# A change to a kernel

A Trainium2 kernel in raw Bass. Each change is traced through the code before it is run; then its result is given, and at the end why.

## The kernel

This version passes the check below. Parts that the changes do not touch are left out, as marked.

~~~python
from contextlib import ExitStack
import concourse.bass as bass
from concourse import mybir
F32 = mybir.dt.float32
BF16 = mybir.dt.bfloat16
I32 = mybir.dt.int32
ALU = mybir.AluOpType
ACT = mybir.ActivationFunctionType
AX_X = mybir.AxisListType.X
P = 128
ROUND = 12582912.0
def xattn_ffn_kernel(
# ... lines 13 to 16 left out
):
    B, L, D = x.shape
    T = ctx_1024.shape[1]
    KC = D // P
# ... lines 21 to 27 left out
    NLIN = L0_ffn_qweights.shape[0]
    NBLK = NLIN // 2
    GROUPS = L0_ffn_scales.shape[2]
    R = L0_ffn_lora_a.shape[1]
# ... lines 32 to 34 left out
    HID = L1_ffn_w1.shape[0]
    HC = HID // P
    SLOTS = 6
    KS = SLOTS * DH
    LN_EPS, RMS_EPS, Q_EPS = 1e-5, 1e-8, 1e-5
    NT = B * L // P
# ... lines 41 to 49 left out
    with ExitStack() as ctx:
        def alloc(stack, name, shape, dt=F32):
            return stack.enter_context(nc.sbuf_tensor(name, shape, dt))
        def sb(name, shape, dt=F32):
            return alloc(ctx, name, shape, dt)
        def sem(name):
            return ctx.enter_context(nc.semaphore(name))
        xs = sb("x_stream", [L, B, D])
# ... lines 58 to 61 left out
        woT = sb("woT", [P, KC, D])
# ... lines 63 to 66 left out
        mhalf = sb("minus_half", [P, B])
# ... lines 68 to 79 left out
        wvT0 = eb("wvT0", [P, KC, D])
        bv_bc = eb("bv_bc", [P, D])
        wk1T = eb("wk1T", [P, KC, D])
        wv1T = eb("wv1T", [P, KC, D])
        wq1T = eb("wq1T", [P, KC, D])
        wffT = eb("wffT", [P, NLIN, KC, D])
        w1T = eb("w1T", [P, KC, HID], BF16)
        w2T = eb("w2T", [P, HC, D], BF16)
        b1parts = eb("b1parts", [P, NBLK, D], BF16)
        b2col = eb("b2col", [P, NBLK, KC])
        gcol = eb("gcol", [P, NBLK, KC])
        bcol = eb("bcol", [P, NBLK, KC])
        mvx = eb("mvx", [L, B, 2])
        bst = eb("bst", [L, B, 6])
# ... lines 94 to 96 left out
        rs1 = eb("rs1", [L, B])
        nmr1 = eb("nmr1", [L, B])
# ... lines 99 to 140 left out
        on = b34("on", [L, D])
# ... lines 142 to 173 left out
        rwq1 = stage(KC * D, KC, D)
        rwkv1 = stage(2 * KC * D, 2 * KC, D)
        rwo1 = stage(KC * D, KC, D)
        rq = stage(NLIN * KC * D, NLIN, KC, D)
        rqi = rq.bitcast(I32)
        deq = stage(NLIN * KC * D, NLIN, KC, D)
        rsc = stage(NLIN * KC * GROUPS, NLIN, KC, GROUPS)
        rla = stage(NLIN * D, NLIN, D)
        rlb = stage(NLIN * KC * R, NLIN, KC, R)
        lbT = stage(NLIN * D, NLIN, D)
        rw1 = stage(HC * D, HC, D)
        rw2 = stage(KC * HID, KC, HID)
# ... lines 186 to 189 left out
        wabs = stage(2)
        wscale = stage(2)
        onesf = stage(P)
        rb1 = stage(NBLK * D, NBLK, D)
        rb1r = stage(NBLK * D, NBLK, D)
        b1p = stage(3 * NBLK * D // 2).bitcast(BF16).rearrange("p (s k d) -> p s k d", s=3, k=NBLK)
# ... lines 196 to 209 left out
        bank = ctx.enter_context(nc.psum_tensor("bank", [P, 8, 512], F32))
# ... lines 211 to 219 left out
        O1 = bank[0:L, 7, KC * L:KC * L + D]
        LIN = [banks(4 * s, 2)[0:L, :].rearrange("p (t d) -> p t d", t=GB) for s in range(2)]
        YT = [bank[:, 4 * s + 2:4 * s + 4, 0:GN] for s in range(2)]
        LINQ = [bank[:, 4 * s:4 * s + 2, 0:GN] for s in range(2)]
        A3 = [bank[:, i, 0:T] for i in range(3)]
        B3 = [bank[:, 3 + i, 0:4 * L] for i in range(3)]
        PV3 = bank[:, 6, 0:HQ * L].rearrange("p (g l) -> p g l", g=HQ)
        F3 = bank[0:L, 7, :].rearrange("p (g n) -> p g n", g=HQ)
        OT3 = bank[:, 7, 0:KC * L].rearrange("p (k l) -> p k l", k=KC)
        O3 = bank[0:L, 7, 256:256 + D]
        M3 = bank[0:6 * H, 7, 0:L // 2].bitcast(BF16)
        Y4 = [bank[:, i, 0:D] for i in range(2)]
# ... lines 232 to 244 stand in the diff
         pool_setup_steps) = sems(
            "identity_made weight_job_made weight_job_copied bk_spread deq_made abs_w_summed "
            "ternary_w_made dve_setup_steps bias_parts_made bias_parts_in_place x_stats_made "
# ... lines 248 to 254 stand in the diff
            eng.drain().then_inc(stage_done[me], 1)
            for e in ENG:
                if e != me and (e, n) != ("sp", 3):
                    eng.wait_ge(stage_done[e], n)
        ctx_in = [sem(f"ctx_in{i}") for i in range(2)]
        (attn1_inputs_turned, attn1_attended, attn1_q_made, attn1_out_made, attn1_scores_made,
# ... lines 261 to 265 left out
         attn1_x_scaled) = sems(
# ... lines 267 to 273 left out
        ffn1_row_stats, ffn1_row_roots = sem("ffn1_row_stats"), sem("ffn1_row_roots")
        k_stored = [sem(f"k_stored{i}") for i in range(2)]
        (lin_stats, mean_var_made, lin_roots, rows_normed, rows_turned, features_ready, lin1_made,
         lin2_made, residual_added, turned_back, x_after_ffn1) = [
            [sem(f"{n}_{s}") for s in "ab"] for n in (
                "lin_stats mean_var_made lin_roots rows_normed rows_turned features_ready lin1_made "
                "lin2_made residual_added turned_back x_after_ffn1").split()]
        q_row_roots, q_row_stats_kept = sem("q_row_roots"), sem("q_row_stats_kept")
        (q_rows_normed, q_rows_turned, q_features_ready, q_product_made, q_parts12_made,
         q_rest_part3_made) = sems(
            "q_rows_normed q_rows_turned q_features_ready q_product_made q_parts12_made "
            "q_rest_part3_made")
        q_stored = [sem(f"q_stored{i}") for i in range(2)]
        half_in = [[sem(f"{n}_heads_in{i}") for i in range(3)] for n in ("low", "high")]
        (ones_rows_made, max_scores_made, head_max_taken, minus_max_steps, minus_max_parts_made,
# ... lines 289 to 291 left out
         v_laid_out, x_plus_bout_made, pads_zeroed, ffn2_row_factor_steps) = sems(
# ... lines 293 to 297 left out
        (x_stored, y_stored, y_tiles_in, x_tiles_in, ternary_w_stored, ffn2_weights_in, ffn2_constants_made,
# ... lines 299 to 301 left out
         ffn2_out_made, result_made) = sems(
# ... lines 303 to 307 left out
        out_stored = [sem(f"out_stored{i}") for i in range(2)]
        def row(b):
            return bass.ds(b, 1)
        def apart(eng, passed):
            eng.sem_inc(passed, 1)
# ... lines 313 to 320 left out
        def over_batches(eng, step, tail=0):
            step(0, 0, 0)
            step(1, 1, 0)
            with eng.Fori(0, (B - 2 - tail) // 2) as i:
                step(2 * i + 2, 0, i + 1)
                step(2 * i + 3, 1, i + 1)
            for b in range(B - tail, B):
                step(b, b % 2, b // 2)
# ... lines 329 to 337 left out
        def over_tiles(eng, step, head, tail):
            for i in range(head):
                step(i, i % 2, i // 2)
            with eng.Fori(0, (NT - head - tail) // 2) as i:
                step(2 * i + head, 0, i + head // 2)
                step(2 * i + head + 1, 1, i + head // 2)
            for i in range(NT - tail, NT):
                step(i, i % 2, i // 2)
        block = ctx.enter_context(nc.Block())
        @block.sync
        def _(sp):
            def attn_w(dst, w):
                sp.dma_start(dst, w.rearrange("(k p) d -> p k d", p=P)).then_inc(attn1_w_loaded, 16)
            attn_w(rWq, L0_xattn_Wq)
            attn_w(rWk, L0_xattn_Wk)
            attn_w(rWv, L0_xattn_Wv)
# ... lines 354 to 381 stand in the diff
            everywhere(bout_bc[:, :], L1_xattn_b_out, D)
            everywhere(asc[:, :], L1_ffn_act_scale, 1)
            everywhere(abi[:, :], L1_ffn_act_bias, 1)
            def load_ctx(b, par, n):
                if not isinstance(b, int) or b >= 2:
                    sp.wait_ge(attn1_attended, b - 1)
                sp.dma_start(cnat[par][:, :, :],
# ... lines 389 to 394 stand in the diff
            sp.wait_ge(bias_parts_in_place, 48)
            stage_end(sp, "sp", 1)
            sp.dma_start(wd[0], w1T[:, :, :].rearrange("p k n -> p (k n)")).then_inc(ternary_w_stored, 16)
# ... lines 398 to 423 left out
            sp.sem_inc(stage_done["sp"], 1)
# ... lines 425 to 427 left out
            def load_half(b, par, half):
                heads = slice(half * H8, (half + 1) * H8)
                at_row = 0
                for part, reps in ((0, 3), (1, 2), (2, 1)):
                    n = reps * DH
                    one = kd[row(b), part, :, heads].rearrange("o d h t -> (o d) (h t)")
                    sp.dma_start(ks[par][at_row:at_row + n, half * H8 * T:(half + 1) * H8 * T],
                                 one.unsqueeze(1).broadcast_to([DH, reps, H8 * T])).then_inc(half_in[half][par], 16)
                    parts = reps
                    sp.dma_start(qs[par][at_row:at_row + n, half * H8 * L:(half + 1) * H8 * L],
                                 qd[0:parts, row(b), half].rearrange("s o d h l -> d (s o) (h l)")).then_inc(half_in[half][par], 16)
# ... lines 439 to 444 left out
            def everywhere_late(dst, vec, n):
                sp.dma_start(dst, vec.rearrange("(a n) -> a n", a=1).broadcast_to([P, n])).then_inc(ffn2_weights_in, 16)
            def store_x(b):
# ... lines 448 to 452 left out
                sp.dma_start(xd[row(b)].rearrange("o l d -> l (o d)"),
                             xs[:, row(b), :].rearrange("p o d -> p (o d)")).then_inc(x_stored, 16)
            def store_y(b):
                sp.wait_ge(y_made, b + 1)
                apart(sp, passed_sp)
                sp.dma_start(yd[row(b)].rearrange("o l d -> l (o d)"),
                             xs[:, row(b), :].rearrange("p o d -> p (o d)")).then_inc(y_stored, 16)
# ... lines 460 to 523 left out
            for par in range(2):
                sp.wait_ge(out_stored[par], 16 * (NT // 2))
        @block.gpsimd
        def _(pool):
            pool.memset(ident[:, :], 0.0).then_inc(pool_setup_steps, 1)
            pool.memset(onesf, 1.0).then_inc(pool_setup_steps, 1)
            pool.memset(ones3[:, :], 0.0).then_inc(pool_setup_steps, 1)
            pool.memset(epsc[:, :], LN_EPS)
            pool.memset(eps4[:, 0:1], LN_EPS)
            pool.memset(eps4[:, 1:2], RMS_EPS)
            pool.memset(mhalf[:, :], -0.5).then_inc(pool_setup_steps, 1)
            pool.wait_ge(pool_setup_steps, 4)
            pool.memset(ones3[0:3, :], 1.0)
            pool.affine_select(out=ident[:, :], in_=ident[:, :], compare_op=ALU.not_equal, fill=1.0,
# ... lines 538 to 552 stand in the diff
                if not isinstance(b, int) or b >= 2:
                    pool.wait_ge(row_term_raw, b - 1)
                    pool.wait_ge(attn1_inputs_turned, b - 1)
                    pool.wait_ge(x_after_attn1, b - 1)
                pool.tensor_tensor(xr[:, :], xs[:, row(b), :].rearrange("p o d -> p (o d)"),
                                   rs1[:, row(b)].broadcast_to([L, D]), ALU.mult).then_inc(attn1_x_scaled, 1)
                pool.wait_ge(attn1_x_scaled, b + 1)
                pool.tensor_tensor(xn[par][:, :], xr[:, :], nmr1[:, row(b)].broadcast_to([L, D]),
                                   ALU.add).then_inc(attn1_x_normed, 1)
                pool.tensor_tensor(xbv[par][:, :], xs[:, row(b), :].rearrange("p o d -> p (o d)"),
                                   bv_bc[0:L, :], ALU.add).then_inc(x_plus_bv_made, 1)
# ... lines 564 to 567 left out
            def split_k(b, par, n):
                pool.wait_ge(k_rest_made, b + 1)
                apart(pool, passed_pool)
                pool.tensor_copy(kp[par][:, 1], kr[:, :, :]).then_inc(k_part2_made, 1)
                pool.wait_ge(k_part2_made, b + 1)
                pool.tensor_tensor(kp[par][:, 2], kr[:, :, :], kp[par][:, 1], ALU.subtract).then_inc(k_part3_made, 1)
            def root2(b):
                pool.wait_ge(ffn1_row_stats, 3 * b + 3)
                pool.tensor_tensor(nmr1[:, row(b)], mvx[:, row(b), 1], epsc[0:L, 0:1], ALU.add).then_inc(ffn1_row_roots, 1)
                pool.wait_ge(ffn1_row_roots, b + 1)
                pool.tensor_tensor(rs1[:, row(b)], nmr1[:, row(b)], mhalf[0:L, 0:1], ALU.pow)
            def step1(b, par, n):
                split_k(b, par, n)
                if not isinstance(b, int) or b < B - 2:
# ... lines 582 to 587 stand in the diff
            def root_rows(i, s):
                e = 2 * i + s
                group = bass.ds(e * GB, GB)
                pool.wait_ge(q_row_stats_kept, e + 1)
                pool.tensor_tensor(nmr1[:, group], mvx[:, group, 1], epsc[0:L, :], ALU.add).then_inc(q_row_roots, 1)
                pool.wait_ge(q_row_roots, 2 * e + 1)
                pool.tensor_tensor(rs1[:, group], nmr1[:, group], mhalf[0:L, 0:GB], ALU.pow).then_inc(q_row_roots, 1)
            def root(i, k, s):
                for half in range(2):
                    e = 2 * (3 * i + k) + half
                    two = slice(2 * half, 2 * half + 2)
                    pool.wait_ge(mean_var_made[s], 2 * (4 * i + k) + half + 1)
                    apart(pool, passed_pool)
                    pool.tensor_scalar(ve2[s][:, two], mv2[s][:, two, 1], LN_EPS, None, ALU.add).then_inc(lin_roots[s], 1)
                    pool.wait_ge(lin_roots[s], 2 * e + 1)
                    pool.tensor_tensor(rs2[s][:, two], ve2[s][:, two], mhalf[0:L, 0:2], ALU.pow).then_inc(lin_roots[s], 1)
# ... lines 604 to 617 left out
            def lay_v(b, par, n):
# ... lines 619 to 624 left out
                pool.tensor_tensor(x_row, x_row, bout_bc[0:L, :], ALU.add).then_inc(x_plus_bout_made, 1)
            def factors4(b):
                chained = [0]
                def link(ins):
                    chained[0] += 1
                    ins.then_inc(ffn2_row_factor_steps, 1)
                    pool.wait_ge(ffn2_row_factor_steps, 10 * b + chained[0])
                    apart(pool, passed_pool)
# ... lines 633 to 643 left out
            def norm_y(b):
# ... lines 645 to 647 left out
                pool.tensor_tensor(x_row, x_row, rs4[:, row(b)].broadcast_to([L, D]), ALU.mult).then_inc(ffn2_row_factor_steps, 1)
                pool.wait_ge(ffn2_row_factor_steps, 10 * b + 9)
                apart(pool, passed_pool)
                pool.tensor_tensor(x_row, x_row, rr4[:, row(b)].broadcast_to([L, D]), ALU.subtract).then_inc(ffn2_row_factor_steps, 1)
                pool.wait_ge(ffn2_row_factor_steps, 10 * b + 10)
                apart(pool, passed_pool)
                pool.tensor_tensor(x_row, x_row, n1_bc[0:L, :], ALU.mult).then_inc(y_made, 1)
            pool.tensor_tensor(k4[:, 0:1], wmean[:, 0:1], wmean[:, 0:1], ALU.mult).then_inc(ffn2_constants_made, 1)
            pool.tensor_scalar(k4[:, 1:2], wmean[:, 1:2], 1.0 / 127.0, None, ALU.mult).then_inc(ffn2_constants_made, 1)
            pool.wait_ge(ffn2_constants_made, 2)
            pool.tensor_tensor(k4[:, 0:1], k4[:, 0:1], asc[:, :], ALU.mult).then_inc(ffn2_constants_made, 1)
# ... lines 659 to 692 left out
            def weigh_h(i, par):
# ... lines 694 to 696 left out
                pool.tensor_tensor(gh[par], th[par], n2_bc, ALU.mult).then_inc(hidden_weighted, 1)
            def root_h(i, par):
                pool.wait_ge(square_sum_made, i + 1)
                apart(pool, passed_pool)
                pool.tensor_scalar(am4[par][:, 4:5], am4[par][:, 3:4], 1.0 / HID, RMS_EPS, ALU.mult, ALU.add).then_inc(hidden_root_steps, 1)
                pool.wait_ge(hidden_root_steps, 2 * i + 1)
                pool.tensor_tensor(am4[par][:, 5:6], am4[par][:, 4:5], mhalf[:, 0:1], ALU.pow).then_inc(hidden_root_steps, 1)
# ... lines 704 to 709 left out
        def _(act):
            job = [0]
            def leave(dst, src, bias=None):
                act.wait_ge(weight_job_made, job[0] + 1)
                if bias is None:
                    act.activation(dst, src, ACT.Copy).then_inc(weight_job_copied, 1)
                else:
                    act.activation(dst, src, ACT.Copy, bias=bias).then_inc(weight_job_copied, 1)
                job[0] += 1
            def jb():
                return bank[:, job[0] % 8, :]
            leave(Aqk[:, :, :], jb().rearrange("p (k d) -> p k d", k=KC))
# ... lines 722 to 740 stand in the diff
            for c in range(0, HC, 2):
                leave(w2T[:, c:c + 2, :], jb().rearrange("p (k d) -> p k d", k=2), bias=-ROUND)
            stage_end(act, "act", 1)
# ... lines 744 to 746 left out
            def step1(b, par, n):
                act.wait_ge(attn1_inputs_turned, b + 1)
                act.activation(ctxT[:, 1, :], KT1[:, 1, :], ACT.Copy).then_inc(ctxT_half1_ready, 1)
                if not isinstance(b, int) or b >= 1:
                    att_out(b - 1, 1 - par)
                act.wait_ge(attn1_exp_bias_made, b + 1)
                act.activation(pr[:, :], S1, ACT.Exp, bias=ebias[:, :], accum_out=psum_row[:, :]).then_inc(attn1_probs_made, 1)
                act.wait_ge(next_k_made, b + 1)
                if not isinstance(b, int) or b >= 2:
                    act.wait_ge(k_stored[par], 96 * n)
                act.activation(kp[par][:, 0], KT1, ACT.Copy).then_inc(k_part1_made, 1)
                act.wait_ge(next_v_made, b + 1)
                act.activation(v_view[0:TP, row(b), :].rearrange("p o n -> p (o n)"), V1, ACT.Copy).then_inc(next_v_copied, 1)
# ... lines 760 to 828 left out
            def xq_out(i, par):
                act.wait_ge(x_int_turned, i + 1)
                act.activation(xqT, XT4[par], ACT.Copy, bias=-ROUND).then_inc(x_intT_ready, 1)
# ... lines 832 to 850 left out
                act.activation(sq4, uh[par], ACT.Square, scale=k4[:, 0:1], bias=abi[:, :],
                               accum_out=am4[par][:, 3:4]).then_inc(square_sum_made, 1)
            def hq_out(i):
# ... lines 854 to 863 stand in the diff
                    relu(i + 1, 1 - par)
                    square(i + 1, 1 - par)
            relu(0, 0)
            xq_out(1, 1)
            square(0, 0)
            over_tiles(act, step4, 4, 4)
            step4(NT, 0, NT // 2)
            step4(NT + 1, 1, NT // 2)
        @block.vector
        def _(dve):
            chain = [0]
            def link(ins):
                chain[0] += 1
                ins.then_inc(dve_setup_steps, 1)
                dve.wait_ge(dve_setup_steps, chain[0])
            dve.wait_ge(attn1_w_loaded, 80)
# ... lines 880 to 894 stand in the diff
                    last = dve.tensor_tensor(
                        deq[:, i, k].rearrange("p (g n) -> p g n", g=GROUPS),
# ... lines 897 to 907 stand in the diff
            dve.wait_ge(abs_w_mean_made, 1)
            link(dve.reciprocal(wscale, wmean[:, :]))
            for j, w in enumerate((rw1, rw2)):
# ... lines 911 to 921 stand in the diff
                dve.wait_ge(x_plus_bv_made, b + 1)
                dve.wait_ge(attn1_inverse_sum_made, b + 1)
                dve.scalar_tensor_tensor(xs[:, row(b), :].rearrange("p o d -> p (o d)"), O1, rinv[:, :],
                                         xbv[par][:, :], ALU.mult, ALU.add).then_inc(x_after_attn1, 1)
            def stats2(b):
                dve.wait_ge(x_after_attn1, b + 1)
                apart(dve, passed_dve)
                dve.bn_stats(bsx[:, :], xs[:, row(b), :].rearrange("p o d -> p (o d)")).then_inc(ffn1_row_stats, 1)
            def aggregate2(b):
                dve.wait_ge(ffn1_row_stats, 3 * b + 1)
                apart(dve, passed_dve)
                dve.bn_aggr(mvb[:, :], bsx[:, :]).then_inc(ffn1_row_stats, 1)
            def keep2(b):
                dve.wait_ge(ffn1_row_stats, 3 * b + 2)
                dve.tensor_copy(mvx[:, row(b), :].rearrange("p o d -> p (o d)"), mvb[:, :]).then_inc(ffn1_row_stats, 1)
            def step1(b, par, n):
                dve.wait_ge(attn1_inputs_turned, b + 1)
                dve.tensor_copy(xnT[:, :, :], XT1).then_inc(attn1_xnT_ready, 1)
                dve.tensor_copy(ctxT[:, 0, :], KT1[:, 0, :]).then_inc(ctxT_half0_ready, 1)
                dve.wait_ge(attn1_x_normed, b + 1)
                dve.tensor_tensor_reduce(out=junk1[:, :], in0=xn[par][:, :], in1=wr_bc[0:L, :], scale=1.0, scalar=0.0,
                                         op0=ALU.mult, op1=ALU.add, accum_out=rraw[:, :]).then_inc(row_term_raw, 1)
                dve.wait_ge(attn1_q_made, b + 1)
                for k in range(KC):
                    last = dve.tensor_scalar(qT[:, k, :], QT1[:, k, :], cq[:, k:k + 1], None, ALU.add)
                last.then_inc(attn1_q_copied, 1)
                dve.wait_ge(row_term_raw, b + 1)
                dve.tensor_scalar(rrow[:, :], rraw[:, :], bqbk[0:L, :], None, ALU.add).then_inc(row_term_made, 1)
                if not isinstance(b, int) or b >= 1:
                    x2(b - 1, 1 - par)
                dve.wait_ge(attn1_scores_made, b + 1)
                dve.tensor_reduce(negmx[:, :], S1, AX_X, ALU.max, negate=True).then_inc(attn1_max_taken, 1)
                dve.wait_ge(attn1_max_taken, b + 1)
                dve.wait_ge(row_term_made, b + 1)
                dve.tensor_tensor(nshift[:, :], negmx[:, :], rrow[:, :], ALU.subtract).then_inc(attn1_shift_made, 1)
                if not isinstance(b, int) or b >= 1:
                    stats2(b - 1)
                dve.wait_ge(attn1_shift_made, b + 1)
                dve.tensor_tensor(ebias[:, :], nshift[:, :], rrow[:, :], ALU.add).then_inc(attn1_exp_bias_made, 1)
                dve.wait_ge(attn1_probs_made, b + 1)
                dve.reciprocal(rinv[:, :], psum_row[:, :]).then_inc(attn1_inverse_sum_made, 1)
                dve.wait_ge(k_part1_made, b + 1)
                if not isinstance(b, int) or b >= 1:
                    dve.wait_ge(k_part3_made, b)
                dve.tensor_tensor(kr[:, :, :], KT1, kp[par][:, 0], ALU.subtract).then_inc(k_rest_made, 1)
                if not isinstance(b, int) or b >= 1:
                    aggregate2(b - 1)
                dve.wait_ge(attn1_probs_turned, b + 1)
# ... lines 970 to 976 stand in the diff
            keep2(B - 1)
            stage_end(dve, "dve", 2)
            def aggregate(e, s, half):
                for t in range(2 * half, 2 * half + 2):
                    dve.wait_ge(lin_stats[s], 4 * e + t + 1)
                    apart(dve, passed_dve)
                    last = dve.bn_aggr(mv2[s][:, t, :], bs2[s][:, t, :])
                last.then_inc(mean_var_made[s], 1)
            def norm_group(s, first):
                for t in range(GB):
                    b = first + t
                    last = dve.tensor_scalar(yn[s][:, t, :], xs[:, row(b), :].rearrange("p o d -> p (o d)"),
# ... lines 989 to 995 left out
            def stats_lin(i, k, s):
                for half in range(2):
                    dve.wait_ge(lin1_made[s], 4 * (3 * i + k) + 2 * half + 2)
                    for t in range(2 * half, 2 * half + 2):
                        dve.bn_stats(bs2[s][:, t, :], LIN[s][:, t, :]).then_inc(lin_stats[s], 1)
                    aggregate(4 * i + k, s, half)
            def norm_lin(i, k, s):
                for half in range(2):
                    dve.wait_ge(mean_var_made[s], 2 * (4 * i + k) + half + 1)
                    dve.wait_ge(lin_roots[s], 2 * (2 * (3 * i + k) + half) + 2)
# ... lines 1006 to 1018 left out
            def x3(i, s):
                group = xs[:, bass.ds((2 * i + s) * GB, GB), :]
                dve.wait_ge(turned_back[s], i + 1)
                dve.tensor_tensor(group, LIN[s], group, ALU.add).then_inc(x_after_ffn1[s], 1)
            def keep(i, s):
                dve.wait_ge(x_after_ffn1[s], i + 1)
                apart(dve, passed_dve)
                for t in range(GB):
                    dve.bn_stats(bs2[s][:, t, :], xs[:, row((2 * i + s) * GB + t), :].rearrange("p o d -> p (o d)")).then_inc(lin_stats[s], 1)
# ... lines 1028 to 1030 left out
                dve.tensor_copy(mvx[:, bass.ds((2 * i + s) * GB, GB), :], mv2[s][:, :, :]).then_inc(q_row_stats_kept, 1)
# ... lines 1032 to 1101 left out
            def x4(b):
# ... lines 1103 to 1105 left out
                dve.tensor_tensor(x_row, O3, x_row, ALU.add).then_inc(x_after_attn2, 1)
            def stats4(b):
                dve.wait_ge(x_after_attn2, b + 1)
                apart(dve, passed_dve)
                dve.bn_stats(bs3[:, :], xs[:, row(b), :].rearrange("p o d -> p (o d)")).then_inc(ffn2_row_stats, 1)
            def aggregate4(b):
                dve.wait_ge(ffn2_row_stats, 3 * b + 1)
                apart(dve, passed_dve)
                dve.bn_aggr(mv3[:, :], bs3[:, :]).then_inc(ffn2_row_stats, 1)
# ... lines 1115 to 1146 left out
            def factor_x(i, par):
# ... lines 1148 to 1150 left out
                dve.tensor_scalar(am4[par][:, 8:9], am4[par][:, 0:1], Q_EPS, 1.0 / 127.0, ALU.max, ALU.mult).then_inc(x_factor_steps, 1)
# ... lines 1152 to 1154 left out
            def round_x(i, par):
                dve.wait_ge(x_factor_steps, 3 * i + 3)
                if not isinstance(i, int) or i >= 2:
                    dve.wait_ge(x_int_turned, i - 1)
                dve.tensor_scalar(xq4[par], yt4[:, row(i), :].rearrange("p o d -> p (o d)"), am4[par][:, 1:2], ROUND,
                                  ALU.mult, ALU.add).then_inc(x_rounded, 1)
            def activate(i, par):
                dve.wait_ge(squares_made, i + 1)
                dve.tensor_scalar(th[par], uh[par], k4[:, 0:1], abi[:, :],
                                  ALU.mult, ALU.add).then_inc(activation_made, 1)
# ... lines 1165 to 1167 left out
            def factor_h(i, par):
# ... lines 1169 to 1171 left out
                dve.tensor_scalar(a[:, 10:11], a[:, 9:10], a[:, 5:6], Q_EPS, ALU.mult, ALU.max).then_inc(hidden_factor_steps, 1)
# ... lines 1173 to 1175 left out
            def scale_h(i, par):
                a = am4[par]
                dve.wait_ge(hidden_factor_steps, 4 * i + 3)
                dve.tensor_scalar(a[:, 6:7], a[:, 12:13], a[:, 5:6], 127.0, ALU.mult, ALU.mult).then_inc(hidden_factor_made, 1)
            def out_factor(i, par):
                dve.tensor_scalar(am4[par][:, 7:8], am4[par][:, 10:11], k4[:, 1:2], None, ALU.mult).then_inc(hidden_factor_steps, 1)
            def round_h(i, par):
# ... lines 1183 to 1185 left out
                dve.tensor_scalar(hq4[par], gh[par], am4[par][:, 6:7], ROUND, ALU.mult, ALU.add).then_inc(hidden_rounded, 1)
            def result(i, par, n):
# ... lines 1188 to 1191 left out
                dve.scalar_tensor_tensor(ot4[par], Y4[par], am4[par][:, 7:8], xt4[:, row(i), :].rearrange("p o d -> p (o d)"),
                                         ALU.mult, ALU.add).then_inc(result_made, 1)
            def step4(i, par, n):
                last = isinstance(i, int) and i >= NT
                past = not isinstance(i, int) or 1 <= i <= NT
# ... lines 1197 to 1204 stand in the diff
                    max_h(i - 1, 1 - par)
                    factor_h(i - 1, 1 - par)
                if more:
# ... lines 1208 to 1210 left out
                    scale_h(i - 1, 1 - par)
                    out_factor(i - 1, 1 - par)
                    round_h(i - 1, 1 - par)
# ... lines 1214 to 1219 stand in the diff
            for i in range(2):
                max_x(i, i)
                factor_x(i, i)
                inverse_x(i, i)
                round_x(i, i)
            norm_o(B - 1)
            x4(B - 1)
            stats4(B - 1)
            aggregate4(B - 1)
            keep4(B - 1)
# ... lines 1230 to 1235 stand in the diff
                if i == 2:
                    dve.wait_ge(y_tiles_in, 16 * (NCH - 1))
                if i == 3:
                    dve.wait_ge(x_tiles_in, 16 * NCH)
# ... lines 1240 to 1244 left out
            with dve.Fori(0, (NT - 4 - late) // 2) as i:
# ... lines 1246 to 1250 left out
        def _(pe):
            mm = pe.matmul
            job = [0]
            def jb():
                if job[0] >= 8:
                    pe.wait_ge(weight_job_copied, job[0] - 7)
                return bank[:, job[0] % 8, :]
            def done(ins):
                ins.then_inc(weight_job_made, 1)
# ... lines 1260 to 1265 left out
            pe.wait_ge(attn1_w_loaded, 80)
# ... lines 1267 to 1272 left out
            done(over_rows(o[:, 0:D], lambda k: bk_bc[:, k, :], lambda k: rWq[:, k, :]))
            o = jb()
            for m in range(KC):
                last = over_rows(o[:, m:m + 1], lambda k: rWk[:, k, m * P:(m + 1) * P], lambda k: bqc[:, k:k + 1])
            done(last)
            o = jb()
            done(over_rows(o[:, 0:1], lambda k: bk_bc[:, k, :], lambda k: bqc[:, k:k + 1]))
            def transposed(w):
                o = jb()
                for k in range(KC):
                    for m in range(KC):
# ... lines 1284 to 1295 stand in the diff
                    for m in range(KC):
                        last = pe.transpose(o[0:R, j * D + m * P:j * D + (m + 1) * P], rlb[:, i + j, m, :], ident[:, :])
                done(last)
            lora_jobs = job[0]
            for i in range(NLIN):
                o = jb()
                pe.wait_ge(weight_job_copied, lora_jobs)
                for k in range(KC):
# ... lines 1304 to 1314 stand in the diff
                for k in range(KC):
# ... lines 1316 to 1321 stand in the diff
                    o = jb()
                    for m in range(4):
                        last = pe.transpose(o[:, m * P:(m + 1) * P], rw1[:, half * 4 + m, k * P:(k + 1) * P], ident[:, :])
                    done(last)
            pe.wait_ge(ternary_w_made, 2)
            for c in range(0, HC, 2):
                o = jb()
                for j in range(2):
                    for m in range(KC):
                        last = pe.transpose(o[:, j * D + m * P:j * D + (m + 1) * P], rw2[:, m, (c + j) * P:(c + j + 1) * P], ident[:, :])
                done(last)
# ... lines 1333 to 1351 left out
            def project(b):
# ... lines 1353 to 1355 left out
                over_rows(O1, lambda k: atT[:, k, :], lambda k: wvT0[:, k, :]).then_inc(attn1_out_made, 1)
            def step1(b, par, n):
                turn_in(b, par, n)
                later = not isinstance(b, int) or b >= 1
                if later:
                    attend(b - 1, 1 - par)
                pe.wait_ge(attn1_xnT_ready, b + 1)
                for m in range(KC):
                    last = over_rows(QT1[:, m, :], lambda k: Aqk[:, k, m * P:(m + 1) * P], lambda k: xnT[:, k, :])
                last.then_inc(attn1_q_made, 1)
                if later:
                    project(b - 1)
                pe.wait_ge(ctxT_half0_ready, b + 1)
                pe.wait_ge(ctxT_half1_ready, b + 1)
                pe.wait_ge(attn1_q_copied, b + 1)
                over_rows(S1, lambda k: qT[:, k, :], lambda k: ctxT[:, k, :]).then_inc(attn1_scores_made, 1)
                for m in range(KC):
                    last = over_rows(KT1[:, m, :], lambda k: wk1T[:, k, m * P:(m + 1) * P], lambda k: ctxT[:, k, :])
                last.then_inc(next_k_made, 1)
                if later:
                    pe.wait_ge(next_v_copied, b)
                for c in range(TC):
                    last = over_rows(V1[:, c * D:(c + 1) * D], lambda k: ctxT[:, k, c * TP:(c + 1) * TP], lambda k: wv1T[:, k, :])
                last.then_inc(next_v_made, 1)
                pe.wait_ge(attn1_probs_made, b + 1)
                for c in range(TC):
                    last = pe.transpose(PT1[:, c, :], pr[:, c * TP:(c + 1) * TP], ident[0:L, 0:L])
                last.then_inc(attn1_probs_turned, 1)
# ... lines 1384 to 1624 left out
~~~

## The check

Each version is built for the chip and then run in the instruction-level simulator with its race detector on. The run must end, and the outputs must be finite and agree with the reference within bounds. A version can fail by a data race, a semaphore race, a deadlock, NaN or inf, wrong values, a read of memory that it has not written, or a refusal by the build. The simulator fills memory that was never written with NaN and refuses most reads of bytes that still belong to an earlier tile. The race detector takes semaphore waits and drains, with what follows from them, as order. Queue order serves between TensorE's matmuls and transposes, except in the row-tile case below; on another engine it does not order a compute instruction's write after an earlier compute instruction's read, whatever the distance. It also counts as data races, when nothing orders them, two engines on one PSUM bank and 32-partition quadrant, reads included; two matmuls from different row tiles of one tiling mode into one bank and quadrant; and two Pool instructions in which different Q7 cores both read or both write the same 16 partitions, the cores being counted from each operand's start partition. A wait on an engine's compute instruction covers its earlier compute instructions. Most reads of SBUF or PSUM bytes last written under another tensor's name are refused, padding included.

## Change 1, to the kernel above

~~~diff
--- before.py
+++ after.py
@@ -232,13 +232,14 @@
         H4 = [banks(2 + 2 * i, 2) for i in range(2)]
         XT4 = [bank[:, 2 + 2 * i, 0:KC * P].rearrange("p (k l) -> p k l", k=KC) for i in range(2)]
         HT4 = bank[:, 6:8, 0:4 * P]
-        W_DEQ = 9 + NLIN // 2 + NLIN
-        W_SUMS = W_DEQ
+        W_DEQ = 5 + NLIN // 2 + NLIN
+        W_SUMS = W_DEQ + NLIN
+        XFIRST = B // 4
         def sems(names):
             return [sem(n) for n in names.split()]
-        (attn1_w_loaded, x_loaded, attn2_w_loaded, ffn1_q_loaded, ffn1_small_loaded,
+        (attn1_w_loaded, first_x_loaded, x_loaded, attn2_w_loaded, ffn1_q_loaded, ffn1_small_loaded, ffn1_cols_loaded,
          broadcasts_loaded, ffn2_w_loaded) = sems(
-            "attn1_w_loaded x_loaded attn2_w_loaded ffn1_q_loaded ffn1_small_loaded "
+            "attn1_w_loaded first_x_loaded x_loaded attn2_w_loaded ffn1_q_loaded ffn1_small_loaded ffn1_cols_loaded "
             "broadcasts_loaded ffn2_w_loaded")
         (identity_made, weight_job_made, weight_job_copied, bk_spread, deq_made, abs_w_summed,
          ternary_w_made, dve_setup_steps, bias_parts_made, bias_parts_in_place, x_stats_made,
@@ -248,7 +249,7 @@
             "pool_setup_steps")
         abs_w_total_made, abs_w_mean_made, adapter_added = sems(
             "abs_w_total_made abs_w_mean_made adapter_added")
-        passed_pool, passed_dve, passed_sp = sems("passed_pool passed_dve passed_sp")
+        passed_pool = passed_dve = passed_sp = passed_act = sem("passed")
         ENG = ("pe", "act", "dve", "pool", "sp")
         stage_done = {e: sem(f"stage_done_{e}") for e in ENG}
         def stage_end(eng, me, n):
@@ -354,28 +355,29 @@
             with nc.allow_non_contiguous_dma(reason="small columns of biases"):
                 sp.dma_start(bqc, L0_xattn_bq.rearrange("(k p) -> p k", p=P)).then_inc(attn1_w_loaded, 16)
                 sp.dma_start(bkc, L0_xattn_bk.rearrange("(k p) -> p k", p=P)).then_inc(attn1_w_loaded, 16)
-            for n in range(4):
+            def load_x(n):
                 q = B // 4
                 sp.dma_start(xs[:, n * q:(n + 1) * q, :],
-                             x[n * q:(n + 1) * q].rearrange("b l d -> l b d")).then_inc(x_loaded, 16)
+                             x[n * q:(n + 1) * q].rearrange("b l d -> l b d")).then_inc(x_loaded if n else first_x_loaded, 16)
+            load_x(0)
+            sp.dma_start(rlb, L0_ffn_lora_b.rearrange("i (k p) r -> p i k r", p=P)).then_inc(ffn1_small_loaded, 16)
+            sp.dma_start(rla[0:R], L0_ffn_lora_a.rearrange("i r d -> r i d")).then_inc(ffn1_small_loaded, 16)
+            sp.dma_start(rsc, L0_ffn_scales.rearrange("i (k p) g -> p i k g", p=P)).then_inc(ffn1_small_loaded, 16)
+            for i in range(0, NLIN, 2):
+                sp.dma_start(rqi[:, i:i + 2], L0_ffn_qweights[i:i + 2].rearrange("i (k p) d -> p i k d", p=P)).then_inc(ffn1_q_loaded, 16)
+            sp.dma_start(rw1, L1_ffn_w1.rearrange("(k p) d -> p k d", p=P)).then_inc(ffn2_w_loaded, 16)
+            sp.dma_start(rw2, L1_ffn_w2.rearrange("(k p) d -> p k d", p=P)).then_inc(ffn2_w_loaded, 16)
             for k in range(KC):
                 for dst, w in ((rwq1, L1_xattn_w_q), (rwkv1, L1_xattn_w_kv)):
                     sp.dma_start(dst[:, k], w[k * P:(k + 1) * P].rearrange("(h d) n -> d h n", h=H8)).then_inc(attn2_w_loaded, 16)
             sp.dma_start(rwkv1[:, KC:2 * KC], L1_xattn_w_kv[D:2 * D].rearrange("(k p) d -> p k d", p=P)).then_inc(attn2_w_loaded, 16)
             sp.dma_start(rwo1, L1_xattn_w_out.rearrange("(k p) d -> p k d", p=P)).then_inc(attn2_w_loaded, 16)
-            for i in range(NLIN):
-                sp.dma_start(rqi[:, i], L0_ffn_qweights[i].rearrange("(k p) d -> p k d", p=P)).then_inc(ffn1_q_loaded, 16)
-                sp.dma_start(rsc[:, i], L0_ffn_scales[i].rearrange("(k p) g -> p k g", p=P)).then_inc(ffn1_small_loaded, 16)
-                sp.dma_start(rlb[:, i], L0_ffn_lora_b[i].rearrange("(k p) r -> p k r", p=P)).then_inc(ffn1_small_loaded, 16)
-            sp.dma_start(rla[0:R], L0_ffn_lora_a.rearrange("i r d -> r i d")).then_inc(ffn1_small_loaded, 16)
-            sp.dma_start(rb1[0:1], L0_ffn_biases.rearrange("(k two) d -> two k d", two=2)[0:1]).then_inc(ffn1_small_loaded, 16)
+            sp.dma_start(rb1[0:1], L0_ffn_biases.rearrange("(k two) d -> two k d", two=2)[0:1]).then_inc(ffn1_cols_loaded, 16)
             with nc.allow_non_contiguous_dma(reason="small columns of biases"):
                 for k in range(NBLK):
-                    sp.dma_start(b2col[:, k], L0_ffn_biases[2 * k + 1].rearrange("(c p) -> p c", p=P)).then_inc(ffn1_small_loaded, 16)
-                    sp.dma_start(gcol[:, k], L0_ffn_ln_gamma[k].rearrange("(c p) -> p c", p=P)).then_inc(ffn1_small_loaded, 16)
-                    sp.dma_start(bcol[:, k], L0_ffn_ln_beta[k].rearrange("(c p) -> p c", p=P)).then_inc(ffn1_small_loaded, 16)
-            sp.dma_start(rw1, L1_ffn_w1.rearrange("(k p) d -> p k d", p=P)).then_inc(ffn2_w_loaded, 16)
-            sp.dma_start(rw2, L1_ffn_w2.rearrange("(k p) d -> p k d", p=P)).then_inc(ffn2_w_loaded, 16)
+                    sp.dma_start(b2col[:, k], L0_ffn_biases[2 * k + 1].rearrange("(c p) -> p c", p=P)).then_inc(ffn1_cols_loaded, 16)
+                    sp.dma_start(gcol[:, k], L0_ffn_ln_gamma[k].rearrange("(c p) -> p c", p=P)).then_inc(ffn1_cols_loaded, 16)
+                    sp.dma_start(bcol[:, k], L0_ffn_ln_beta[k].rearrange("(c p) -> p c", p=P)).then_inc(ffn1_cols_loaded, 16)
             def everywhere(dst, vec, n):
                 sp.dma_start(dst, vec.rearrange("(a n) -> a n", a=1).broadcast_to([P, n])).then_inc(broadcasts_loaded, 16)
             everywhere(bv_bc[:, :], L0_xattn_bv, D)
@@ -389,6 +391,8 @@
                              ctx_1024[row(b)].rearrange("o (c p) d -> p (o c) d", p=TP)).then_inc(ctx_in[par], 16)
             load_ctx(0, 0, 0)
             load_ctx(1, 1, 0)
+            for n in range(1, 4):
+                load_x(n)
             sp.wait_ge(bias_parts_made, 3)
             for s in range(3):
                 sp.dma_start(b1parts[s:s + 1], b1p[0:1, s]).then_inc(bias_parts_in_place, 16)
@@ -538,15 +542,17 @@
                                base=0, pattern=[[-1, P]], channel_multiplier=1).then_inc(pool_setup_steps, 1)
             pool.wait_ge(pool_setup_steps, 5)
             pool.tensor_copy(identb[:, :], ident[:, :]).then_inc(identity_made, 1)
-            pool.wait_ge(x_stats_made, B)
-            pool.tensor_scalar(nmr1[:, :], mvx[:, :, 1], LN_EPS, None, ALU.add).then_inc(pool_setup_steps, 1)
-            pool.wait_ge(pool_setup_steps, 6)
-            pool.tensor_tensor(rs1[:, :], nmr1[:, :], mhalf[0:L, :], ALU.pow).then_inc(pool_setup_steps, 1)
-            pool.wait_ge(pool_setup_steps, 7)
-            pool.tensor_tensor(nmr1[:, :], mvx[:, :, 0], rs1[:, :], ALU.mult).then_inc(pool_setup_steps, 1)
-            pool.wait_ge(pool_setup_steps, 8)
-            pool.tensor_scalar(nmr1[:, :], nmr1[:, :], -1.0, None, ALU.mult).then_inc(pool_setup_steps, 1)
-            pool.wait_ge(pool_setup_steps, 9)
+            def x_factors(cols, done, step):
+                pool.wait_ge(x_stats_made, done)
+                pool.tensor_scalar(nmr1[:, cols], mvx[:, cols, 1], LN_EPS, None, ALU.add).then_inc(pool_setup_steps, 1)
+                pool.wait_ge(pool_setup_steps, step + 1)
+                pool.tensor_tensor(rs1[:, cols], nmr1[:, cols], mhalf[0:L, cols], ALU.pow).then_inc(pool_setup_steps, 1)
+                pool.wait_ge(pool_setup_steps, step + 2)
+                pool.tensor_tensor(nmr1[:, cols], mvx[:, cols, 0], rs1[:, cols], ALU.mult).then_inc(pool_setup_steps, 1)
+                pool.wait_ge(pool_setup_steps, step + 3)
+                pool.tensor_scalar(nmr1[:, cols], nmr1[:, cols], -1.0, None, ALU.mult).then_inc(pool_setup_steps, 1)
+                pool.wait_ge(pool_setup_steps, step + 4)
+            x_factors(slice(0, XFIRST), XFIRST, 5)
             def norm_x(b, par, n):
                 if not isinstance(b, int) or b >= 1:
                     pool.wait_ge(attn1_x_normed, b)
@@ -582,6 +588,8 @@
                     norm_x(b + 2, par, n + 1)
                 if not isinstance(b, int) or b >= 1:
                     root2(b - 1)
+                if isinstance(b, int) and b == 1:
+                    x_factors(slice(XFIRST, B), B, 9)
             over_batches(pool, step1, tail=2)
             root2(B - 1)
             stage_end(pool, "pool", 2)
@@ -722,19 +730,20 @@
             leave(wr_bc[:, :], jb()[:, 0:D])
             leave(cq[:, :], jb()[:, 0:KC])
             leave(bqbk[:, :], jb()[:, 0:1])
-            for dst in (wvT0, wk1T, wv1T, wq1T, woT):
-                leave(dst[:, :, :], jb().rearrange("p (k d) -> p k d", k=KC))
+            leave(wvT0[:, :, :], jb().rearrange("p (k d) -> p k d", k=KC))
             for i in range(NLIN // 2):
                 leave(lbT[0:R, 2 * i:2 * i + 2], jb()[0:R, :].rearrange("p (k d) -> p k d", k=2))
+            for i in range(NLIN):
+                leave(wffT[:, i], jb().rearrange("p (k d) -> p k d", k=KC))
             act.wait_ge(ffn2_w_loaded, 32)
             act.activation(wjunk, rw1.rearrange("p k d -> p (k d)"), ACT.Abs, accum_out=wabs[:, 0:1]).then_inc(abs_w_summed, 1)
             act.wait_ge(abs_w_summed, 1)
             act.activation(wjunk, rw2.rearrange("p k d -> p (k d)"), ACT.Abs, accum_out=wabs[:, 1:2]).then_inc(abs_w_summed, 1)
-            for i in range(NLIN):
-                leave(wffT[:, i], jb().rearrange("p (k d) -> p k d", k=KC))
             job[0] += NLIN
             act.wait_ge(adapter_added, NLIN)
             act.sem_inc(weight_job_copied, NLIN)
+            for dst in (wk1T, wv1T, wq1T, woT):
+                leave(dst[:, :, :], jb().rearrange("p (k d) -> p k d", k=KC))
             for k in range(KC):
                 for half in range(2):
                     leave(w1T[:, k, half * 512:(half + 1) * 512], jb(), bias=-ROUND)
@@ -854,10 +863,10 @@
                 act.wait_ge(hidden_int_turned, i + 1)
                 act.activation(hqT.rearrange("p (a c) l -> p a (c l)", a=2), HT4, ACT.Copy, bias=-ROUND).then_inc(hidden_intT_ready, 1)
             def step4(i, par, n):
+                if not isinstance(i, int) or i < NT - 2:
+                    xq_out(i + 2, par)
                 if not isinstance(i, int) or i >= 2:
                     hq_out(i - 2)
-                if not isinstance(i, int) or i < NT - 2:
-                    xq_out(i + 2, par)
                 if not isinstance(i, int) or i < NT:
                     squares(i, par)
                 if not isinstance(i, int) or i < NT - 1:
@@ -880,15 +889,18 @@
             for k in range(KC):
                 last = dve.tensor_copy(bk_bc[:, k, :], bkc[:, k:k + 1].broadcast_to([P, P]))
             last.then_inc(bk_spread, 1)
-            dve.wait_ge(x_loaded, 64)
-            for b in range(B):
-                dve.bn_stats(bst[:, b, :], xs[:, b, :]).then_inc(dve_setup_steps, 1)
-            chain[0] += B
-            for b in range(B):
-                dve.wait_ge(dve_setup_steps, b + 1)
-                dve.bn_aggr(mvx[:, b, :], bst[:, b, :]).then_inc(x_stats_made, 1)
-            dve.wait_ge(ffn1_q_loaded, 16 * NLIN)
-            dve.wait_ge(ffn1_small_loaded, 16 * (2 * NLIN + 2 + 3 * NBLK))
+            def x_stats(first, end):
+                base = chain[0]
+                for b in range(first, end):
+                    dve.bn_stats(bst[:, b, :], xs[:, b, :]).then_inc(dve_setup_steps, 1)
+                chain[0] += end - first
+                for b in range(first, end):
+                    dve.wait_ge(dve_setup_steps, base + b - first + 1)
+                    dve.bn_aggr(mvx[:, b, :], bst[:, b, :]).then_inc(x_stats_made, 1)
+            dve.wait_ge(first_x_loaded, 16)
+            x_stats(0, XFIRST)
+            dve.wait_ge(ffn1_q_loaded, 16 * (NLIN // 2))
+            dve.wait_ge(ffn1_small_loaded, 48)
             for i in range(NLIN):
                 link(dve.tensor_scalar(deq[:, i], rqi[:, i], 1.0 / 7.5, -1.0, ALU.mult, ALU.add))
                 for k in range(KC):
@@ -897,11 +909,11 @@
                         deq[:, i, k].rearrange("p (g n) -> p g n", g=GROUPS),
                         rsc[:, i, k].unsqueeze(2).broadcast_to([P, GROUPS, D // GROUPS]), ALU.mult)
                 last.then_inc(deq_made, 1)
-            link(dve.tensor_copy(b1p[0:1, 0], rb1[0:1]))
-            link(dve.tensor_tensor(rb1r[0:1], rb1[0:1], b1p[0:1, 0], ALU.subtract))
-            link(dve.tensor_copy(b1p[0:1, 1], rb1r[0:1]))
-            link(dve.tensor_tensor(b1p[0:1, 2], rb1r[0:1], b1p[0:1, 1], ALU.subtract))
-            dve.memset(b1parts[:, :, :], 0.0).then_inc(bias_parts_made, 3)
+            for i in range(NLIN):
+                dve.wait_ge(weight_job_made, W_DEQ + i + 1)
+                dve.wait_ge(weight_job_copied, W_DEQ - NLIN + i + 1)
+                dve.tensor_tensor(wffT[:, i], bank[:, (W_DEQ + i) % 8, :].rearrange("p (k d) -> p k d", k=KC),
+                                  wffT[:, i], ALU.add).then_inc(adapter_added, 1)
             dve.wait_ge(abs_w_total_made, 1)
             dve.tensor_scalar(wmean[:, :], bank[:, W_SUMS % 8, 0:2], 1.0 / (HID * D), Q_EPS,
                               ALU.mult, ALU.max).then_inc(abs_w_mean_made, 1)
@@ -911,11 +923,12 @@
                 w = w.rearrange("p k d -> p (k d)")
                 link(dve.tensor_scalar(w, w, wscale[:, j:j + 1], ROUND, ALU.mult, ALU.add))
                 dve.tensor_scalar(w, w, ROUND + 1.0, ROUND - 1.0, ALU.min, ALU.max).then_inc(ternary_w_made, 1)
-            for i in range(NLIN):
-                dve.wait_ge(weight_job_made, W_DEQ + i + 1)
-                dve.wait_ge(weight_job_copied, W_DEQ - NLIN + i + 1)
-                dve.tensor_tensor(wffT[:, i], bank[:, (W_DEQ + i) % 8, :].rearrange("p (k d) -> p k d", k=KC),
-                                  wffT[:, i], ALU.add).then_inc(adapter_added, 1)
+            dve.wait_ge(ffn1_cols_loaded, 16 * (1 + 3 * NBLK))
+            link(dve.tensor_copy(b1p[0:1, 0], rb1[0:1]))
+            link(dve.tensor_tensor(rb1r[0:1], rb1[0:1], b1p[0:1, 0], ALU.subtract))
+            link(dve.tensor_copy(b1p[0:1, 1], rb1r[0:1]))
+            link(dve.tensor_tensor(b1p[0:1, 2], rb1r[0:1], b1p[0:1, 1], ALU.subtract))
+            dve.memset(b1parts[:, :, :], 0.0).then_inc(bias_parts_made, 3)
             stage_end(dve, "dve", 1)
             def x2(b, par):
                 dve.wait_ge(attn1_out_made, b + 1)
@@ -970,7 +983,14 @@
                 dve.tensor_copy(prT[:, :, :], PT1).then_inc(attn1_probsT_copied, 1)
                 if not isinstance(b, int) or b >= 1:
                     keep2(b - 1)
-            over_batches(dve, step1)
+            def step1_and_stats(b, par, n):
+                step1(b, par, n)
+                if isinstance(b, int) and b < 2:
+                    if b == 0:
+                        dve.wait_ge(x_loaded, 48)
+                    half = (B - XFIRST) // 2
+                    x_stats(XFIRST + b * half, XFIRST + (b + 1) * half)
+            over_batches(dve, step1_and_stats)
             x2(B - 1, 1)
             stats2(B - 1)
             aggregate2(B - 1)
@@ -1197,8 +1217,6 @@
                 more = not isinstance(i, int) or i < NT - 3
                 if not last:
                     activate(i, par)
-                if not isinstance(i, int) or i < NT - 2:
-                    round_x(i + 2, par)
                 if not isinstance(i, int) or i >= 3:
                     result(i - 3, 1 - par, n - 2 + par)
                 if past:
@@ -1214,6 +1232,7 @@
                 if more:
                     factor_x(i + 3, 1 - par)
                     inverse_x(i + 3, 1 - par)
+                    round_x(i + 3, 1 - par)
             over_thirds(dve, step3)
             dve.wait_ge(ffn2_constants_made, 3)
             dve.wait_ge(y_tiles_in, 16)
@@ -1230,6 +1249,7 @@
             max_x(2, 0)
             factor_x(2, 0)
             inverse_x(2, 0)
+            round_x(2, 0)
             late = CH * (NCH - 1) - 3
             assert late % 2 == 0
             for i in range(4):
@@ -1284,12 +1304,7 @@
                         last = pe.transpose(o[:, k * D + m * P:k * D + (m + 1) * P], w[:, m, k * P:(k + 1) * P], ident[:, :])
                 done(last)
             transposed(rWv)
-            pe.wait_ge(attn2_w_loaded, 96)
-            transposed(rwkv1[:, 0:KC])
-            transposed(rwkv1[:, KC:2 * KC])
-            transposed(rwq1)
-            transposed(rwo1)
-            pe.wait_ge(ffn1_small_loaded, 16 * (2 * NLIN + 2 + 3 * NBLK))
+            pe.wait_ge(ffn1_small_loaded, 48)
             for i in range(0, NLIN, 2):
                 o = jb()
                 for j in range(2):
@@ -1304,11 +1319,6 @@
                     last = mm(o[:, k * D:(k + 1) * D], rla[0:R, i, k * P:(k + 1) * P], lbT[0:R, i, :],
                               start=True, stop=True)
                 done(last)
-            o = jb()
-            assert job[0] == W_SUMS
-            pe.wait_ge(abs_w_summed, 2)
-            mm(o[:, 0:2], onesf, wabs, start=True, stop=True).then_inc(abs_w_total_made, 1)
-            pe.wait_ge(abs_w_mean_made, 1)
             for i in range(NLIN):
                 o = jb()
                 pe.wait_ge(deq_made, i + 1)
@@ -1316,6 +1326,16 @@
                     for m in range(KC):
                         last = pe.transpose(o[:, k * D + m * P:k * D + (m + 1) * P], deq[:, i, m, k * P:(k + 1) * P], ident[:, :])
                 done(last)
+            o = jb()
+            assert job[0] == W_SUMS
+            pe.wait_ge(abs_w_summed, 2)
+            mm(o[:, 0:2], onesf, wabs, start=True, stop=True).then_inc(abs_w_total_made, 1)
+            pe.wait_ge(abs_w_mean_made, 1)
+            pe.wait_ge(attn2_w_loaded, 96)
+            transposed(rwkv1[:, 0:KC])
+            transposed(rwkv1[:, KC:2 * KC])
+            transposed(rwq1)
+            transposed(rwo1)
             pe.wait_ge(ternary_w_made, 1)
             for k in range(KC):
                 for half in range(2):
~~~

### Trace

**Step 1. The hunks.**
- Job constants: `W_DEQ` goes from 9 to 5 plus terms, `W_SUMS = W_DEQ + NLIN`, `XFIRST = B // 4`. New semaphores are `first_x_loaded` and `ffn1_cols_loaded`.
- The `passed_*` names become one semaphore.
- SP loads: x quarter 0 early and 1 to 3 late; `rlb` and `rsc` merged, `rla` earlier; `rqi` in pairs; `rb1` and the columns on their own semaphore.
- Pool: `x_factors` in two column ranges, on `nmr1`, `rs1`, `mvx`, `pool_setup_steps`.
- ACT setup: the `leave` order. ACT step4: `xq_out` before `hq_out`.
- DVE setup: `x_stats`, the adapter sums earlier, the bias parts later. DVE stage 2: the remaining statistics. DVE step4: `round_x` one step earlier.
- PE setup: job order, and the place of the sums.

**Step 2. Do the job numbers agree on three engines?** PE makes Aqk, wr, cq, bqbk and wvT0 (jobs 0 to 4), then NLIN/2 lora transposes, NLIN products, NLIN deq transposes, the sums, and four transposes. ACT leaves five, then NLIN/2 into `lbT`, then NLIN into `wffT`, does `job[0] += NLIN`, then leaves wk1T, wv1T, wq1T, woT. PE's sources for those are K, V, q, o in the same order. NLIN is not printed. With 6 as a trial, `W_DEQ` = 14 and `W_SUMS` = 20, and `assert job[0] == W_SUMS` holds. DVE waits `weight_job_copied` at 14-6+i+1 = 9+i; `wffT[:, i]` is job 8+i, so its copy is the one that meets the wait.

**Step 3. PSUM reuse, with the trial numbers.** Deq jobs 14 to 19 use banks 6,7,0,1,2,3. The sums use bank 4, after `jb()` waits for 13 copies; job 12, the former user of bank 4, is among them. DVE reads bank 4 before `abs_w_mean_made`, which PE awaits before job 20 reuses it. Job 21 takes bank 5 at 14 copies. Job 22 takes bank 6 and needs 15, which arrives only through `act.sem_inc(weight_job_copied, NLIN)` behind `adapter_added >= NLIN`. DVE has read all adapter banks by then, so no bank conflict appears.

**Step 4. Can setup lock in a circle?** PE deq job 19 needs 12 copies, and ACT supplies 14 without waiting for DVE. ACT then takes the absolute sums, which need only DMAs, and waits for the adapters. DVE now performs the adapters before `abs_w_total_made`. Had NLIN been 8, the sums' `jb()` would need `W_DEQ + 1`, supplied by the `sem_inc`; that depends on DVE adapters and PE deq jobs, all ahead of the sums. The chain runs forward.

**Step 5. Load counts.** `ffn1_small_loaded` gets three DMAs, 48, and both readers wait 48. `ffn1_q_loaded` gets NLIN/2 DMAs, and the wait is `16 * (NLIN // 2)`. The columns get 1 + 3*NBLK, and the wait matches. Every wait asks the full total, so partial completion of mixed DMAs cannot meet it. `attn2_w_loaded` is 2*KC + 2 DMAs, 96 for KC = 2. `x_loaded` gets three, 48, and `first_x_loaded` gets 16.

**Step 6. Is the four-dimensional source legal?** `"i (k p) d -> p i k d"` has i stride D*D = KC*P*D and k stride P*D, so i and k form one even step; the destination is contiguous behind the partition. The same holds for `rlb` and `rsc`. The partition stays dim 0 on the SBUF side. The Trainium skill does not state a dimension limit for this DMA; merged, the pattern has three.

**Step 7. Who orders gcol, bcol and b2col now?** PE no longer waits for them in setup. DVE waits `ffn1_cols_loaded` before `stage_end(dve, "dve", 1)`, and each engine awaits DVE's stage mark, so block readers in later stages are covered. The bias parts: the memset's `bias_parts_made` by 3 follows the last `b1p` write on DVE, and SP waits for 3. SP blocks there, but no printed setup engine needs a later SP transfer before reaching its stage end.

**Step 8. Are x columns read before they land?** `norm_x(b + 2)` in Pool step 0 reads column 2 and in step 1 column 3; only afterwards comes `x_factors(slice(XFIRST, B), B, 9)`. Column 4 is next. This needs XFIRST at least 4, hence B at least 16. B is not printed; the head and tail of four tiles and the groups of four batches, taken in pairs, point to at least that. DVE waits `x_loaded, 48` after step 0, takes columns XFIRST onward in two halves, and Pool's wait for `x_stats_made >= B` carries the DMA order to Pool.

**Step 9. Does that wait lock?** Pool step 1 first does `split_k(1)`, then `norm_x(3)`, which waits `x_after_attn1 >= 2`. That is `x2(1)` in DVE step 2, past both statistics blocks. `x2(1)` needs `attn1_x_normed >= 3` at most, given by Pool step 0. DVE's later `k_part3_made >= 2` comes from `split_k(1)`, already issued. So the statistics are complete before Pool asks.

**Step 10. Step counters.** Pool's first call starts at 5 and reaches 9; the second starts at 9 and ends at 13. DVE uses `base = chain[0]` and advances it, so later `link` values fit. The second call's base is the setup total. `half` = 6 for B = 16 covers 4 to 9 and 10 to 15. `keep2(b-1)` writes early `mvx` rows, disjoint from those, and `root2(0)` writes column 0.

**Step 11. The single `passed` semaphore.** Printed uses are only `sem_inc` through `apart`; no printed wait names it. Increments from several engines can then meet no wait wrongly.

**Step 12. round_x.** Rounds 0, 1, 2 come before the loop, and step i does i+3 while i < NT-3, so the last is NT-1. `round_x(i+3)` awaits `x_int_turned >= i+2`, the turn of tile i+1, which is the earlier user of that parity of `xq4`. Its factor columns were written just above and are awaited by `x_factor_steps`. ACT's `xq_out(i+1)` in step i-1 already depended on that turn, so the wait adds no circle visible here.

**Step 13. ACT swap.** `xq_out(i+2)` now precedes `hq_out(i-2)`. If PE made the output product of i-2 before turning x(i+2), this would hang; if that turn preceded the hidden product of i+1, `xqT` would be overwritten too soon. PE's step4 is left out, so neither is decided. XT4 of i+2 shares its bank with H4 of tile i, whose `relu(i)` was issued a step earlier, so the earlier copy is at least possible.

**Step 14. Weighing.** No printed line gives a fault. The riskiest new access is Pool's late read of x columns, closed by `dve.wait_ge(x_loaded, 48)` and `x_stats_made >= B`. What remains is the hidden PE order in step4, where the fault would be a hang or `xqT` overwritten too soon, and the unprinted B. A pass is forecast.

Verdict before the run: it passes the check (chance of passing: 82 in 100).

### Result

The version passed the check. It also gave the right result on a Trainium2 chip.

## Why change 1 passed

A near version failed with a semaphore race:

~~~text
SemaphoreRace: SP (I-88) increments semaphore 101:x_loaded from 16 to 32 and is not ordered after DVE (I-2995)'s wait for it >= 16, which can be met by SP (I-57) (incremented it to 16) and also by this update: on hardware the wait may pass after either.
~~~

From that version to this one:

~~~diff
--- before.py
+++ after.py
@@ -238,7 +238,7 @@
         def sems(names):
             return [sem(n) for n in names.split()]
-        (attn1_w_loaded, x_loaded, attn2_w_loaded, ffn1_q_loaded, ffn1_small_loaded, ffn1_cols_loaded,
+        (attn1_w_loaded, first_x_loaded, x_loaded, attn2_w_loaded, ffn1_q_loaded, ffn1_small_loaded, ffn1_cols_loaded,
          broadcasts_loaded, ffn2_w_loaded) = sems(
-            "attn1_w_loaded x_loaded attn2_w_loaded ffn1_q_loaded ffn1_small_loaded ffn1_cols_loaded "
+            "attn1_w_loaded first_x_loaded x_loaded attn2_w_loaded ffn1_q_loaded ffn1_small_loaded ffn1_cols_loaded "
             "broadcasts_loaded ffn2_w_loaded")
         (identity_made, weight_job_made, weight_job_copied, bk_spread, deq_made, abs_w_summed,
@@ -359,5 +359,5 @@
                 q = B // 4
                 sp.dma_start(xs[:, n * q:(n + 1) * q, :],
-                             x[n * q:(n + 1) * q].rearrange("b l d -> l b d")).then_inc(x_loaded, 16)
+                             x[n * q:(n + 1) * q].rearrange("b l d -> l b d")).then_inc(x_loaded if n else first_x_loaded, 16)
             load_x(0)
             sp.dma_start(rlb, L0_ffn_lora_b.rearrange("i (k p) r -> p i k r", p=P)).then_inc(ffn1_small_loaded, 16)
@@ -898,5 +898,5 @@
                     dve.wait_ge(dve_setup_steps, base + b - first + 1)
                     dve.bn_aggr(mvx[:, b, :], bst[:, b, :]).then_inc(x_stats_made, 1)
-            dve.wait_ge(x_loaded, 16)
+            dve.wait_ge(first_x_loaded, 16)
             x_stats(0, XFIRST)
             dve.wait_ge(ffn1_q_loaded, 16 * (NLIN // 2))
@@ -988,5 +988,5 @@
                 if isinstance(b, int) and b < 2:
                     if b == 0:
-                        dve.wait_ge(x_loaded, 64)
+                        dve.wait_ge(x_loaded, 48)
                     half = (B - XFIRST) // 2
                     x_stats(XFIRST + b * half, XFIRST + (b + 1) * half)
~~~

The change lets DVE start the x statistics on the first quarter, and the later loads are ordered neither after its wait nor after the first load, so its wait must name that DMA alone. It does: `x_loaded if n else first_x_loaded` puts only `load_x(0)` on `first_x_loaded`, and DVE waits `first_x_loaded, 16`. Quarters 1 to 3 give `x_loaded` 3 × 16 = 48, and the later `dve.wait_ge(x_loaded, 48)` asks for all of it.

The near version put all four loads on `x_loaded` and waited for 16. The message says that SP (I-88) increments it from 16 to 32 and is not ordered after DVE (I-2995)'s wait for 16, which SP (I-57) can meet "and also by this update". I-57 is likely `load_x(0)` and I-88 likely the first of the late loads. Nothing held that load back until DVE had passed or the first load had completed.

The deciding rule is the one behind the message: a wait is a race when it can also be met by an increment that it did not count and that is ordered neither after the wait nor after the increments it counted. The DMA page gives the chip's side: up to 16 SDMA engines add to the semaphore independently, so two DMAs in flight on one semaphore can fill a count of 16 before the earlier has fully landed. On a chip `bn_stats` could then read stale x; not run. The near version's wait for 64 was the full total of its four loads; the split makes that 48.

The trace in hindsight. Step 5 decided it: `first_x_loaded` gets 16, `x_loaded` gets three DMAs for 48, and full totals on the load semaphores it lists leave no partial count to be met. Step 14 named the x wait among its closing lines. Recounted: 6 × 16 = 96 for `attn2_w_loaded` with KC = 2, Pool steps 5 to 9 to 13, and job 22 needing 15 copies with NLIN = 6.



Steps 2 to 4 used a trial NLIN, and steps 8 and 10 guessed B. Step 13 left PE's step4 open because it is not printed. The pass settles in the simulator that the swap of `xq_out` and `hq_out` neither hangs nor races and that the late columns are ready; the chip run adds a right result.

To carry over. When a load is split so that a consumer starts on its first part, check that the early wait's semaphore counts only that part, or that the other parts' loads are ordered after that wait or after the first part's load, and that the remaining parts' wait asks for their recounted full total.
